# A change to a kernel

A Trainium2 kernel in raw Bass. Each change is traced through the code before it is run; then its result is given, and at the end why.

## The inputs

The reference program's inputs, by name, type and shape:

~~~text
L0_attn_x: float32 [16, 512, 128]
L0_attn_gate_w: float32 [8, 128]
L0_attn_q_w: float32 [128, 128]
L0_attn_k_w: float32 [8, 128, 128]
L0_attn_v_w: float32 [8, 128, 128]
L0_attn_fmq1_w: float32 [16, 16]
L0_attn_fmq2_w: float32 [16, 16]
L0_attn_fmk1_w: float32 [16, 16]
L0_attn_fmk2_w: float32 [16, 16]
L0_attn_norm_w: float32 [16]
L0_attn_o_w: float32 [128, 128]
L0_ffn_lin0_w: float32 [128, 128]
L0_ffn_lin0_b: float32 [128]
L0_ffn_swi1_w1: float32 [128, 128]
L0_ffn_swi1_b1: float32 [128]
L0_ffn_swi1_w2: float32 [128, 128]
L0_ffn_swi1_b2: float32 [128]
L0_ffn_gate_w: float32 [8, 128]
L0_ffn_exp_w1: float32 [8, 128, 128]
L0_ffn_exp_w3: float32 [8, 128, 128]
L0_ffn_exp_w2: float32 [8, 128, 128]
L0_ffn_sh_w1: float32 [128, 256]
L0_ffn_sh_w3: float32 [128, 256]
L0_ffn_sh_w2: float32 [256, 128]
L0_ffn_lin1_w: float32 [128, 128]
L0_ffn_lin1_b: float32 [128]
L0_ffn_swi2_w1: float32 [128, 128]
L0_ffn_swi2_b1: float32 [128]
L0_ffn_swi2_w2: float32 [128, 128]
L0_ffn_swi2_b2: float32 [128]
L0_c: float32 [16, 128]
L0_wmod: float32 [128, 768]
~~~

## The kernel

This version passes the check below. Parts that the changes do not touch are left out, as marked.

~~~python
from contextlib import ExitStack
import concourse.bass as bass
from concourse import mybir
ALU = mybir.AluOpType
ACT = mybir.ActivationFunctionType
AX = mybir.AxisListType
F32 = mybir.dt.float32
F32R = mybir.dt.float32r
BF16 = mybir.dt.bfloat16
U32 = mybir.dt.uint32
I32 = mybir.dt.int32
P = 128
D = 128
NB = 16
S = 512
NT = S // P
TILES = NB * NT
E = 8
TOPA = 2
TOPF = 4
CAP = 256
H = 8
DK = 16
ROW = 2 * D
KV = 3 * P
SUPER = (4, 6, 6)
BLOCKS = tuple(-(-(NT * TOPA * n + E - 1) // 4) * 4 for n in SUPER)
NS = len(SUPER)
B0 = tuple(sum(SUPER[:s]) for s in range(NS + 1))
C0 = tuple(sum(BLOCKS[:s]) for s in range(NS + 1))
NBK = C0[NS]
PAIRS = NBK // 2
SH = 2
EPS = 1e-5
BIG = 1.0e4
LOW = -1.0e30
ZW = 1024
def bcast(ap, shape):
    return ap.to_broadcast(shape) if hasattr(ap, "to_broadcast") else ap.broadcast_to(shape)
def past(eng, semaphore, value):
    if not isinstance(value, int) or value > 0:
        eng.wait_ge(semaphore, value)
def adaln_block(nc, x, gate_wT, q_w, k_w, v_wT, fmT, norm_c, o_wT, lin0, lin0_b, s1w1, s1b1, s1w2, s1b2, fgateT,
                ew1, ew3, ew2, shw1, shw3, shw2, lin1, lin1_b, s2w1, s2b1, s2w2, s2b2, cT, wmod, out):
    ctx = ExitStack()
    with ctx:
        def sb(name, shape, dt=F32):
            return ctx.enter_context(nc.sbuf_tensor(name, shape, dt))
        def sem(name):
            return ctx.enter_context(nc.semaphore(name))
        hs = [nc.dram_tensor(f"routed_rows{s}", [BLOCKS[s] * P, ROW], F32, kind="Internal").ap() for s in range(NS)]
        orow = [nc.dram_tensor(f"attended_rows{s}", [BLOCKS[s] * P, D], F32, kind="Internal").ap() for s in range(NS)]
        gr = nc.dram_tensor("gate_rows", [NB, D], F32, kind="Internal").ap()
        cw = nc.dram_tensor("weight_rows", [NB, E * NT, P], F32, kind="Internal").ap()
        bank = [ctx.enter_context(nc.psum_tensor(f"bank{i}", [P, 512], F32)) for i in range(4)]
        wide = ctx.enter_context(nc.psum_tensor("wide", [P, 4, 512], F32))
        bank += [wide[:, i, :] for i in range(4)]
        PASSES = ((0, 0), (1, 0), (0, 1))
        x_all = sb("x_all", [P, TILES, D])
        hq = sb("hq", [P, TILES, ROW])
        ident = sb("ident", [P, P])
        headm = sb("headm", [P, P])
        parity = sb("parity", [P, 2])
        reach = sb("reach", [P, 2, P])
        column = sb("column", [P, P])
        eslot = sb("eslot", [P, E])
        mods = sb("mods", [P, 6, NB])
# ... lines 68 to 76 left out
        kmask = sb("kmask", [P, NBK])
        erel = sb("erel", [P, NBK])
        carry = sb("carry", [P, NBK])
        expert = sb("expert", [P, NBK], I32)
        pa = ExitStack()
        def pb(name, shape, dt=F32):
            return pa.enter_context(nc.sbuf_tensor(name, shape, dt))
# ... lines 84 to 88 left out
        def kept(name, shape, dt=F32):
            return pp.enter_context(nc.sbuf_tensor(name, shape, dt))
        gst = kept("gst", [P, 2, NT * TOPA, D])
        NV = NT * H + NT
# ... lines 93 to 100 left out
        RT = 4 * NT
# ... lines 102 to 111 left out
        CHUNKS = (2, 4, 4)
        ROWS = tuple(n // c for n, c in zip(BLOCKS, CHUNKS))
# ... lines 114 to 119 left out
        before = wq[:, :, :, :].rearrange("p b e i -> p (b e i)")[:, 0:E * E].rearrange("p (e f) -> p e f", e=E)
        sel127 = logit[:, :, :].rearrange("p t e -> p (t e)")
        slot, first, ends = (wfull[:, :, :].rearrange("q b t -> q (b t)")[:, NBK * i:NBK * i + NBK] for i in range(3))
        which = kept("which", [P, NBK])
# ... lines 124 to 128 left out
        def early(name, shape, dt=F32):
            return ph.enter_context(nc.sbuf_tensor(name, shape, dt))
# ... lines 131 to 146 left out
        selb = early("selb", [P, NT * B0[2], E], BF16)
        selb_late = hq[:, 0, D:ROW].bitcast(BF16).rearrange("p (t e) -> p t e", e=E)
        linT = work[:, 3, 0:2 * P].rearrange("p (a c) -> p a c", c=P)
        def chosen(s0, s1):
            if s0 < 2:
                return selb[:, NT * B0[s0]:NT * B0[s1], :]
            return selb_late[:, NT * (B0[s0] - B0[2]):NT * (B0[s1] - B0[2]), :]
        MASKS = 17 + 2 * NS
        NW0, NW1 = 7, 1 + 6 + 6 + 8
        QUARTER = NB // 4
        NORM = {2: (QUARTER, 2 * QUARTER), 6: (2 * QUARTER, 3 * QUARTER), 10: (3 * QUARTER, NB)}
        COUNT = 5
        CHOOSE, COUNTS, BASES, SEGMENTS = 1, (8,), 11, 15
        TABLE = {1: 17, 2: 34}
        EXPONENT, WEIGHTS = 50, 52
        LINEAR = 60
# ... lines 163 to 175 left out
        s_ch = sem("vector_chain")
# ... lines 177 to 198 left out
        s_last = sem("last_ends_spread")
        s_tab = sem("block_tables_ready")
        s_ws = sem("slot_weights_ready")
        s_lin = sem("linear_kept")
# ... lines 203 to 206 left out
        s_lp = sem("linear_products")
        w1s, w3s, w2s = (hq[:, t:t + (E + SH) // 2, :].rearrange("p t (a c) -> p (t a) c", c=P)
                         for t in range(TILES - 3 * (E + SH) // 2, TILES, (E + SH) // 2))
        s_routed = sem("tiles_routed")
        s_scat = [sem(f"rows_scattered{s}") for s in range(NS)]
        def scatter(pool, t, k):
            s = sum(t >= NT * b for b in B0[1:])
            pool.indirect_dma_start(hs[s], bass.IndirectOffsetOnAxis(idxs[:, t, k:k + 1], 0), hq[:, t, :], None,
                                    bounds_check=BLOCKS[s] * P - 1, oob_is_err=False).then_inc(s_scat[s], 16)
        def newton(dve, link, dev, var, y, t):
            link(dve.reciprocal(y, dev))
            link(dve.tensor_tensor(t, y, y, ALU.mult))
            link(dve.tensor_tensor(t, t, var, ALU.mult))
            link(dve.tensor_scalar(t, t, -0.5, 1.5, ALU.mult, ALU.add))
            link(dve.tensor_tensor(y, y, t, ALU.mult))
        def norm_stats(dve, link, mean, stats, var, t):
            link(dve.tensor_tensor(mean, stats[:, :, 1], stats[:, :, 4], ALU.add))
            link(dve.tensor_scalar(mean, mean, 0.5, None, ALU.mult))
            link(dve.tensor_tensor(t, stats[:, :, 1], stats[:, :, 4], ALU.subtract))
            link(dve.tensor_tensor(t, t, t, ALU.mult))
            link(dve.tensor_scalar(t, t, 0.25, EPS, ALU.mult, ALU.add))
            link(dve.tensor_tensor(var, stats[:, :, 2], stats[:, :, 5], ALU.add))
            link(dve.scalar_tensor_tensor(out=var, in0=var, scalar=1.0 / D, in1=t, op0=ALU.mult, op1=ALU.add))
        def tiles_of(lo, hi):
            return slice(NT * lo, NT * hi)
        def views(s0, s1):
            tiles = tiles_of(B0[s0], B0[s1])
            return [v[:, tiles, :] for v in (tw[0], tw[1], tw[3], tw[2], selp, lg)] + [v[:, tiles] for v in ta]
        count = [0]
        def chained(dve, ins):
            count[0] += 1
            ins.then_inc(s_ch, 1)
            dve.wait_ge(s_ch, count[0])
# ... lines 240 to 265 left out
        def keep_counts(dve, s, ps):
            one, two, upto, t, prod, pos, m, kept, row = views(s, s + 1)
            size = NT * SUPER[s]
            chained(dve, dve.tensor_copy(pos, ps[:, 0:size * E].rearrange("p (t e) -> p t e", e=E)))
            chained(dve, dve.tensor_copy(upto, ps[:, size * E:2 * size * E].rearrange("p (t e) -> p t e", e=E)))
# ... lines 271 to 285 left out
        def indices(dve, s, k):
            one, two, upto, t, prod, pos, m, kept, row = views(s, s + 1)
            chained(dve, dve.tensor_tensor(prod, (one, two)[k], pos, ALU.mult))
            chained(dve, dve.tensor_reduce(row, prod, AX.X, ALU.add))
            chained(dve, dve.tensor_copy(idxs[:, tiles_of(B0[s], B0[s + 1]), k], row))
            if k:
                dve.sem_inc(s_routed, 1)
# ... lines 293 to 306 left out
        def table(dve, s, part):
            nb, nk, nr = SUPER[s], BLOCKS[s], ROWS[s]
            cs = slice(C0[s], C0[s + 1])
            if part < 3 * CHUNKS[s]:
                chunk, step = divmod(part, 3)
                rows_ = slice(C0[s] + chunk * nr, C0[s] + (chunk + 1) * nr)
                within = spare[:, 0:nr * nb * E].rearrange("p (k c) -> p k c", k=nr)
                if step == 0:
# ... lines 315 to 341 left out
            else:
                ps = bank[3][:, 3 * P:3 * P + nk] if s else bank[2][:, 0:nk]
                dve.wait_ge(s_last, s + 1)
                chained(dve, dve.tensor_tensor(erel[:, C0[s] + 1:C0[s + 1]], ps[:, 0:nk - 1],
                                               first[:, C0[s] + 1:C0[s + 1]], ALU.subtract))
                chained(dve, dve.memset(erel[:, C0[s]:C0[s] + 1], -1.0))
                chained(dve, dve.tensor_scalar(carry[:, cs], erel[:, cs], float(P), None, ALU.is_gt))
                dve.sem_inc(s_tab, 1)
        def slot_weights(dve, part):
            one, two, upto, t, prod, pos, m, kept, row = views(0, NS)
# ... lines 352 to 398 left out
        def count_group(pe, s, ps):
            pe.wait_ge(s_selb, min(s, 2) + 1)
            nt = NT * SUPER[s]
            flat = chosen(s, s + 1).rearrange("p t e -> p (t e)")
            for d in range(nt):
                pe.matmul(ps[:, d * E:nt * E], (ones if d else tri)[:, :], flat[:, 0:(nt - d) * E],
                          start=(d == 0), stop=(d == nt - 1), skip_group_check=True)
            for d in range(nt):
                mm = pe.matmul(ps[:, (nt + d) * E:2 * nt * E], ones[:, :], flat[:, 0:(nt - d) * E],
                               start=(d == 0), stop=(d == nt - 1), skip_group_check=True)
            mm.then_inc(s_cnt, 1)
        def routing_sync(sp):
# ... lines 411 to 419 left out
            def zero_rows(s):
                zr = BLOCKS[s] * ROW // ZW
                sp.dma_start(hs[s].rearrange("(p r) w -> p (r w)", p=P)
                             .rearrange("p (r w) -> p r w", w=ZW),
                             zero[:, :, :].to_broadcast([P, zr, ZW])).then_inc(s_z[s], 16)
# ... lines 425 to 439 left out
            sp.wait_ge(s_bound, 1)
            with nc.allow_non_contiguous_dma("gates turned on their way, 8 KB"):
                sp.dma_start(gr.rearrange("b d -> d b"), mods[:, 2, :]).then_inc(s_gr, 16)
            for s in range(NS):
                sp.wait_ge(s_z[s], 16)
            sp.wait_ge(s_gr, 16)
        def routing_gpsimd(pool):
            made = [0]
            def link(ins):
                made[0] += 1
                ins.then_inc(s_mask, 1)
                pool.wait_ge(s_mask, made[0])
# ... lines 452 to 462 left out
            link(pool.affine_select(out=sel127[:, :], in_=sel127[:, :], compare_op=ALU.not_equal, fill=1.0,
                                    base=1 - P, pattern=[[0, P]], channel_multiplier=1))
            link(pool.iota(column[:, :], [[1, P]], base=0, channel_multiplier=0,
                           allow_small_or_imprecise_dtypes=True))
            link(pool.iota(reach[:, :, :], [[0, 2], [1, P]], base=0, channel_multiplier=0,
# ... lines 468 to 470 left out
            for s in range(NS):
                link(pool.iota(slot[:, C0[s]:C0[s + 1]], [[P, BLOCKS[s]]], base=0, channel_multiplier=1,
                               allow_small_or_imprecise_dtypes=True))
                link(pool.iota(first[:, C0[s]:C0[s + 1]], [[P, BLOCKS[s]]], base=0, channel_multiplier=0,
                               allow_small_or_imprecise_dtypes=True))
            link(pool.iota(steps128[:, :], [[P, NT * max(SUPER)]], base=0, channel_multiplier=0,
# ... lines 477 to 508 left out
        def routing_scalar(act):
# ... lines 510 to 518 left out
            def deviation(n, lo, hi):
                act.wait_ge(s_var, n)
                tiles = tiles_of(lo, hi)
                act.activation(ta[1][:, tiles], ta[0][:, tiles], ACT.Sqrt).then_inc(s_sq, 1)
            deviation(1, 0, QUARTER)
            act.wait_ge(s_mods, 1)
            def step(i, u, at):
# ... lines 526 to 529 left out
                if at:
                    act.wait_ge(s_hb, i)
                    act.activation(hq[:, bass.ds((i - 1) * NT, NT), 0:D],
                                   bank[6][:, :].rearrange("p (i d) -> p i d", d=D), ACT.Copy).then_inc(s_hqh, 1)
                if at < NB:
# ... lines 535 to 537 left out
                if at:
                    act.wait_ge(s_qb, i)
                    act.activation(hq[:, bass.ds((i - 1) * NT, NT), D:ROW],
                                   bank[7][:, :].rearrange("p (i d) -> p i d", d=D), ACT.Copy).then_inc(s_hqq, 1)
            def split_weights():
                act.wait_ge(s_wts, 16 * NW1)
                for w, parts in ((w1s, w1p), (w3s, w3p), (w2s, w2p)):
                    act.activation(parts[:, 0, :, :], w[:, :, :], ACT.Copy).then_inc(s_wh, 1)
            for i in range(NB + 1):
# ... lines 547 to 551 left out
                if i in NORM:
                    deviation(2 + list(NORM).index(i), *NORM[i])
        def routing_tensor(pe):
            pe.wait_ge(s_w0, 16 * NW0)
# ... lines 556 to 611 left out
            pe.wait_ge(s_seg, 1)
            pe.matmul(bank[2][:, 0:C0[1]], sel127[:, :], ends[:, 0:C0[1]], start=True, stop=True).then_inc(s_last, 1)
            count_group(pe, 1, wide[:, 1, :])
            pe.wait_ge(s_hqh, NB)
            pe.wait_ge(s_hqq, NB)
            pe.wait_ge(s_lg, NB)
        def routing_vector(dve):
            def link(ins):
                chained(dve, ins)
            def stats_of(b):
                if b % QUARTER == 0:
                    dve.wait_ge(s_x[b // QUARTER], 16)
                for t in range(NT * b, NT * b + NT):
                    dve.bn_stats(stats[:, t, :], x_all[:, t, :]).then_inc(s_ch, 1)
                count[0] += NT
            def norm_of(n, lo, hi):
                tiles = tiles_of(lo, hi)
                dve.wait_ge(s_ch, count[0])
                norm_stats(dve, link, mean[:, tiles], stats[:, tiles, :], ta[0][:, tiles], ta[2][:, tiles])
                dve.sem_inc(s_var, 1)
                dve.wait_ge(s_sq, n)
                newton(dve, link, ta[1][:, tiles], ta[0][:, tiles], rstd[:, tiles], ta[2][:, tiles])
            def bound_gates():
                for j in (2, 5):
                    link(dve.tensor_scalar(sgn[:, :], mods[:, j, :], 0.0, 2.0, ALU.is_ge, ALU.mult))
                    link(dve.tensor_scalar(sgn[:, :], sgn[:, :], -1.0, None, ALU.add))
                    link(dve.tensor_tensor(mods[:, j, :], mods[:, j, :], sgn[:, :], ALU.mult))
                    link(dve.tensor_scalar(mods[:, j, :], mods[:, j, :], 0.25, None, ALU.max))
                    link(dve.tensor_tensor(mods[:, j, :], mods[:, j, :], sgn[:, :], ALU.mult))
# ... lines 641 to 653 left out
            def normalise(b, u):
                past(dve, s_xT, b - 1)
                for k in range(NT):
                    t = b * NT + k
                    ins = dve.tensor_scalar(xh[:, u, k, :], x_all[:, t, :], mean[:, bass.ds(t, 1)],
                                            rstd[:, bass.ds(t, 1)], ALU.subtract, ALU.mult)
                ins.then_inc(s_xh, 1)
            def step(i, u, at):
                if at < NB - 1:
                    normalise(i + 1, 1 - u)
                if at:
                    dve.wait_ge(s_lgp, i)
                    dve.tensor_copy(lg[:, bass.ds((i - 1) * NT, NT), :],
                                    bank[1][:, 0:NT * E].rearrange("p (i e) -> p i e", e=E)).then_inc(s_lg, 1)
                if at < NB:
                    dve.wait_ge(s_q1, i + 1)
                    past(dve, s_qb, i - 1)
                    dve.scalar_tensor_tensor(out=qT[:, u, :], in0=bank[3 + 2 * u][:, :], scalar=DK ** -0.5,
                                             in1=q1s[:, u, :], op0=ALU.mult, op1=ALU.mult).then_inc(s_qf, 1)
            normalise(0, 0)
            for i in range(NB + 1):
# ... lines 675 to 680 left out
                if i in NORM:
                    norm_of(2 + list(NORM).index(i), *NORM[i])
                if i == 4:
                    for part in range(7):
# ... lines 685 to 718 left out
        ph.close()
        h_all = hq[:, :, D:ROW]
        s_os = [sem("attended_stored0"), sem("attended_stored1")]
        s_g = [sem("rows_gathered0"), sem("rows_gathered1")]
# ... lines 723 to 751 left out
        PERIOD, GATHER, CHAIN, ROUTE = 10, 18, 10, 33
        J1 = [C0[1] + 38 + PERIOD * b for b in range(NB)]
        assert all(J1[B0[s]] - GATHER >= C0[s + 1] + 3 for s in range(NS))
        SPREAD = 21
        FIRST_LATE = sum(j - 18 < NBK for j in J1)
        def at(step, slot, batches=NB):
            b, rest = divmod(slot - step - J1[0], PERIOD)
            return b if rest == 0 and 0 <= b < batches else None
        def group(step, slot):
            b = at(step + 16, slot)
            return b // 4 if b is not None and b % 4 == 3 else None
        def gate_row(b):
            return jm[:, b % 2 * P:(b % 2 + 1) * P]
        def gated(b):
            return jm[:, (2 + b % 2) * P:(3 + b % 2) * P]
        def load_gate(sp, b):
            if b >= 2:
                sp.wait_ge(s_ow, b - 1)
            else:
                sp.wait_ge(s_ws, 1)
            sp.dma_start(gate_row(b), gr[b].unsqueeze(0).to_broadcast([P, D])).then_inc(s_gl[b % 2], 16)
        def halves_of(b):
            return gst[:, b % 2, :, :].rearrange("p (i s) d -> p i s d", s=TOPA)
        def post_pool(pool, slot):
            for k in range(NT * TOPA):
                b = at(max(k // 2, k - 2) - GATHER, slot)
                if b is not None:
                    u, s = b % 2, sum(b >= x for x in B0[1:])
                    if k == 0:
                        for i in range(2):
                            pool.wait_ge(s_os[i], 16 * ((C0[s + 1] // 2 + 1 - i) // 2))
                        if b >= 2:
                            pool.wait_ge(s_onT, b - 1)
                        else:
                            pool.wait_ge(s_ws, 1)
                    t = b * NT + k // TOPA
                    pool.indirect_dma_start(gst[:, u, k, :], None, orow[s],
                                            bass.IndirectOffsetOnAxis(idxs[:, t, k % TOPA:k % TOPA + 1], 0),
                                            bounds_check=BLOCKS[s] * P - 1, oob_is_err=False).then_inc(s_g[u], 16)
            b = at(-2, slot)
            if b is not None:
                gv = halves_of(b)
                r = inv[:, 0:NT * H].rearrange("p (i h) -> p i h", h=H)
                pool.wait_ge(s_nc, CHAIN * (b + 1))
                pool.tensor_tensor(gv[:, :, 1, :].rearrange("p i (h d) -> p i h d", d=DK),
                                   gv[:, :, 0, :].rearrange("p i (h d) -> p i h d", d=DK),
                                   r.unsqueeze(3).to_broadcast([P, NT, H, DK]), ALU.mult).then_inc(s_on, 1)
            b = at(-1, slot)
            if b is not None:
                pool.wait_ge(s_gl[b % 2], 16 * (b // 2 + 1))
                if b >= 2:
                    pool.wait_ge(s_y, b - 1)
                pool.tensor_tensor(gated(b), oT[:, :], gate_row(b), ALU.mult).then_inc(s_ow, 1)
# ... lines 805 to 855 left out
            def turn_job(src):
                for i in range(NT):
                    mm = pe.transpose(bank[3][:, i * P:(i + 1) * P], src[:, i, :], ident[:, :])
                return mm
            def by_tile(src):
                return src[:, :].rearrange("p (i d) -> p i d", d=D)
            def product(w, src):
                return pe.matmul(bank[3][:, :], w, src, start=True, stop=True)
# ... lines 864 to 938 left out
                def link(n, ins):
                    ins.then_inc(s_nc, 1)
                    dve.wait_ge(s_nc, CHAIN * b + n)
# ... lines 942 to 957 left out
                def link(n, ins):
                    ins.then_inc(s_rk, 1)
                    dve.wait_ge(s_rk, ROUTE * r + n)
# ... lines 961 to 986 left out
                else:
                    link(32, dve.reciprocal(m, m))
                    if r:
                        dve.wait_ge(s_wt, r)
                    link(33, dve.tensor_tensor(wq[:, :, :, :].rearrange("p b e i -> p b i e"),
                                               ex[:, :, :].rearrange("p (b i) e -> p b i e", i=NT),
                                               m.rearrange("p (b i) -> p b i", i=NT).unsqueeze(3)
                                               .to_broadcast([P, 4, NT, E]), ALU.mult))
            b = at(-8, slot)
            if b is not None:
                dve.wait_ge(s_gw, 2 * b + 2)
                gv = halves_of(b)
                dve.tensor_tensor(gv[:, :, 0, :], gv[:, :, 0, :], gv[:, :, 1, :], ALU.add).then_inc(s_gs, 1)
            b = at(-6, slot)
            if b is not None:
                v = var[:, 0:NT * H]
                dve.wait_ge(s_gq, b + 1)
                dve.tensor_reduce(v.rearrange("p (i h) -> p i h", h=H),
                                  halves_of(b)[:, :, 1, :].rearrange("p i (h d) -> p i h d", d=DK), AX.X,
                                  ALU.add).then_inc(s_cc, 1)
                dve.wait_ge(s_cc, 2 * b + 1)
                dve.tensor_scalar(v, v, 1.0 / DK, EPS, ALU.mult, ALU.add).then_inc(s_cc, 1)
                dve.wait_ge(s_cc, 2 * b + 2)
            b = at(3, slot)
            if b is not None:
                dve.wait_ge(s_x2, b + 1)
                for i in range(NT):
                    ins = dve.bn_stats(bst[:, i, :], x_all[:, b * NT + i, :])
                ins.then_inc(s_ne, 1)
                dve.wait_ge(s_ne, 2 * b + 1)
                for i in range(NT):
                    ins = dve.bn_aggr(mv[:, i, :], bst[:, i, :])
                ins.then_inc(s_ne, 1)
                dve.wait_ge(s_ne, 2 * b + 2)
                dve.tensor_scalar(var[:, NT * H:NV], mv[:, :, 1], EPS, None, ALU.add).then_inc(s_nv, 1)
                dve.wait_ge(s_nv, b + 1)
            for step, ops in ((-6, (1, 4)), (-5, (4, 8)), (-4, (8, CHAIN + 1))):
                b = at(step, slot, NB + 1)
                if b is not None:
                    invert(b, *ops)
                    if step == -4 and b:
                        dve.scalar_tensor_tensor(out=offset[:, :], in0=mv[:, :, 0], scalar=-1.0,
                                                 in1=inv[:, NT * H:NV], op0=ALU.mult,
                                                 op1=ALU.mult).then_inc(s_no, 1)
            for part in range(1, 12):
                r = group(part, slot)
                if r is not None:
                    route(r, part)
        def store_weights(sp, r):
            sp.wait_ge(s_wc, r + 1)
            sp.dma_start(cw[4 * r:4 * r + 4].rearrange("b q t -> q b t"), wrow[:, :, :]).then_inc(s_cw, 16)
        s_cb = [sem("weight_rows_loaded0"), sem("weight_rows_loaded1")]
        def rows_of(u, lo, hi):
            return hq[:, (u * E + lo) * NT:(u * E + hi) * NT, 0:D]
        def load_weights(sp, b):
            if b % 4 == 0:
                sp.wait_ge(s_cw, 16 * (b // 4 + 1))
            sp.dma_start(rows_of(1 - b % 2, 0, E),
                         cw[b].unsqueeze(0).to_broadcast([P, E * NT, P])).then_inc(s_cb[b % 2], 16)
        ph = ExitStack()
        def tb(name, shape, dt=F32):
            return ph.enter_context(nc.sbuf_tensor(name, shape, dt))
        rows = tb("rows", [P, 3, 2, ROW])
        k1s = tb("k1s", [P, 2, P])
        vx = tb("vx", [P, 6, H, 2 * DK])
        turned = tb("turned", [P, 3, 2, 2, P])
        kx = tb("kx", [P, 2, 2, 2 * P])
        att = tb("att", [P, 2, 4, 2 * P])
        sh = tb("sh", [P, 2, P])
        kf, km, qm, sm = (hq[:, 4 * i:4 * i + 4, 0:D] for i in range(4))
        assert NT * B0[1] >= 16
        oTs = tb("oTs", [P, 2 * P])
        ob = tb("ob", [P, 2, 2, D])
        s_ld = [sem(f"rows_loaded{i}") for i in range(3)]
        s_t = sem("rows_turned")
        s_te = sem("turned_copied")
        s_kv = sem("k_v_products")
        s_ve = sem("k1_v_copied")
        s_vz = sem("first_state_zero")
        s_vx = sem("zeros_between")
        s_kf = sem("k_features")
        s_km = sem("k_features_masked")
        s_kt = sem("k_turned")
        s_kx = sem("k_heads_split")
        s_qm = sem("q_masked")
        s_s = sem("scores_ready")
        s_a = sem("scores_masked")
        s_st = sem("states_ready")
        s_sh = sem("states_masked")
        s_sm = sem("states_summed")
        s_o = sem("attended")
        s_oc = sem("attended_copied")
        s_ot = sem("attended_turned")
        s_oe = sem("attended_rows_ready")
        def here(g):
            return 0 <= g < PAIRS
        def is_block(n):
            return 0 <= n < NBK
        ITERATIONS = range(-6, NBK)
        def attention_gpsimd(pool):
            sent = [NT * TOPA * B0[1]]
            def scatters(n):
                for s in range(1, NS):
                    lo, hi = NT * TOPA * B0[s], NT * TOPA * B0[s + 1]
                    begin, end = max(C0[s - 1] - 6, 0), C0[s] - 14
                    while lo <= sent[0] < hi and (sent[0] - lo) * (end - begin) <= (n - begin) * (hi - lo):
                        if sent[0] == lo:
                            pool.wait_ge(s_routed, min(s, 2) + 1)
                            pool.wait_ge(s_z[s], 16)
                        scatter(pool, sent[0] // TOPA, sent[0] % TOPA)
                        sent[0] += 1
            for n in ITERATIONS:
                if n > 0:
                    pool.wait_ge(s_a, n)
                post_pool(pool, n)
                scatters(n)
            assert sent[0] == NT * TOPA * NB
        def attention_sync(sp):
            hv = [t.rearrange("(g a p) w -> g p a w", a=2, p=P) for t in hs]
            ov = [t.rearrange("(g a p) d -> g p a d", a=2, p=P) for t in orow]
            def part(g):
                s = sum(2 * g >= c for c in C0[1:])
                return s, g - C0[s] // 2
            def load(g):
                s, i = part(g)
                if i == 0:
                    sp.wait_ge(s_scat[s], 16 * NT * TOPA * SUPER[s])
                if g >= 3:
                    sp.wait_ge(s_t, g - 2)
                sp.dma_start(rows[:, g % 3, :, :], hv[s][i]).then_inc(s_ld[g % 3], 16)
            def store(g):
                sp.wait_ge(s_oe, g + 1)
                s, i = part(g)
                sp.dma_start(ov[s][i], ob[:, g % 2, :, :]).then_inc(s_os[g % 2], 16)
            for g in range(3):
                load(g)
            for h in range(-3, PAIRS):
                if 3 <= h + 6 < PAIRS:
                    load(h + 6)
                if here(h):
                    store(h)
                b = at(-18, 2 * h)
                if b is not None:
                    load_gate(sp, b)
                if 2 * h == J1[3] + 38:
                    store_weights(sp, 0)
                    load_weights(sp, 0)
        def attention_scalar(act):
            def keep_turned(g):
                act.wait_ge(s_t, g + 1)
                if g >= 3:
                    act.wait_ge(s_s, 2 * g - 4)
                    act.wait_ge(s_qm, 2 * g - 4)
                act.activation(turned[:, g % 3, :, :, :].rearrange("p k a c -> p (k a c)"), bank[0][:, :],
                               ACT.Copy).then_inc(s_te, 1)
            def keep_products(n):
                act.wait_ge(s_kv, n + 1)
                if n >= 2:
                    act.wait_ge(s_kf, n - 1)
                act.activation(k1s[:, n % 2, :], bank[1][:, 0:P], ACT.Copy)
                if n >= 6:
                    act.wait_ge(s_o, n - 5)
                act.activation(vx[:, n % 6, :, 0:DK], bank[1][:, P:2 * P].rearrange("q (h d) -> q h d", d=DK),
                               ACT.Copy).then_inc(s_ve, 1)
            def split_heads(g):
                act.wait_ge(s_kt, g + 1)
                if g >= 2:
                    act.wait_ge(s_s, 2 * g - 2)
                for par in range(2):
                    ins = act.activation(kx[:, g % 2, par, :], bank[0][:, 0:2 * P], ACT.Copy,
                                         scale=parity[:, par:par + 1])
                ins.then_inc(s_kx, 1)
            def mask_k(n):
                if n in C0:
                    act.wait_ge(s_tab, C0.index(n) + 1)
                act.wait_ge(s_kf, n + 1)
                if n >= 4:
                    act.wait_ge(s_st, n - 3)
                act.activation(km[:, n % 4, :], kf[:, n % 4, :], ACT.Copy,
                               scale=kmask[:, n:n + 1]).then_inc(s_km, 1)
            def keep_outputs(g):
                act.wait_ge(s_o, 2 * g + 2)
                if g:
                    act.wait_ge(s_ot, g)
                act.activation(oTs[:, :], bank[2][:, 0:2 * P], ACT.Copy).then_inc(s_oc, 1)
            def output_rows(g):
                act.wait_ge(s_ot, g + 1)
                act.wait_ge(s_kt, min(g + 3, PAIRS))
                if g >= 2:
                    act.wait_ge(s_os[g % 2], 16 * (g // 2))
                act.activation(ob[:, g % 2, :, :].rearrange("p a d -> p (a d)"), bank[0][:, 2 * P:4 * P],
                               ACT.Copy).then_inc(s_oe, 1)
# ... lines 1179 to 1191 left out
            def exponent(n):
                if n == EXPONENT:
                    act.wait_ge(s_e0, 3)
                    act.activation(wslot[:, :, 1], wslot[:, :, 1], ACT.Exp).then_inc(s_e1, 1)
            act.wait_ge(s_vx, 1)
            for n in ITERATIONS:
                h, odd = divmod(n, 2)
                if odd and here(h):
                    keep_outputs(h)
                if is_block(n + 4):
                    mask_k(n + 4)
                if is_block(n + 5):
                    keep_products(n + 5)
                if not odd and here(h + 3):
# ... lines 1206 to 1214 left out
        def attention_tensor(pe):
            place = [pe.alloc_register(f"expert{i}") for i in range(4)]
            def turn(g):
                pe.wait_ge(s_ld[g % 3], 16 * (g // 3 + 1))
                if g:
                    pe.wait_ge(s_te, g)
                if g >= 2:
                    pe.wait_ge(s_kx, g - 1)
# ... lines 1223 to 1229 left out
            def keys_values(n):
                if n in C0:
                    pe.wait_ge(s_tab, C0.index(n) + 1)
                if n % 4 == 0:
                    pe.load(place, expert[0:1, n:n + 4])
                w = pe.snap(place[n % 4], min_val=0, max_val=(E - 1) * KV)
                pe.wait_ge(s_te, n // 2 + 1)
                if n:
                    pe.wait_ge(s_kf, n)
                pe.matmul(bank[1][:, 0:KV], turned[:, n // 2 % 3, 0, n % 2, :], kvw[:, bass.ds(w, KV)], start=True,
                          stop=True).then_inc(s_kv, 1)
            def turn_k(g):
                pe.wait_ge(s_te, min(g + 2, PAIRS))
                for n in (2 * g, 2 * g + 1):
                    pe.wait_ge(s_kf, n + 1)
                    mm = pe.transpose(bank[0][:, n % 2 * P:(n % 2 + 1) * P], kf[:, n % 4, :], ident[:, :])
                mm.then_inc(s_kt, 1)
            def turn_outputs(g):
                pe.wait_ge(s_oc, g + 1)
                pe.wait_ge(s_te, min(g + 4, PAIRS))
                for a in range(2):
                    mm = pe.transpose(bank[0][:, (2 + a) * P:(3 + a) * P], oTs[:, a * P:(a + 1) * P], ident[:, :])
                mm.then_inc(s_ot, 1)
            def scores(n):
                pe.wait_ge(s_kx, n // 2 + 1)
                if n:
                    pe.wait_ge(s_a, n)
                a = n % 2
                for par in range(2):
                    for p in range(4):
                        r = slice(32 * p, 32 * p + 32)
                        mm = pe.matmul(wide[:, p, par * P:(par + 1) * P], kx[r, n // 2 % 2, par, a * P:(a + 1) * P],
                                       turned[r, n // 2 % 3, 1, a, :], start=True, stop=True)
                mm.then_inc(s_s, 1)
            def last_ends(n):
                for s in range(1, NS):
                    if n == TABLE[s] + 3 * CHUNKS[s] + 2:
                        pe.wait_ge(s_seg, s + 1)
                        pe.wait_ge(s_tab, s)
                        if s == 1:
                            pe.wait_ge(s_kc, NS - 2)
                        pe.matmul(bank[3][:, 3 * P:3 * P + BLOCKS[s]], sel127[:, :], ends[:, C0[s]:C0[s + 1]],
                                  start=True, stop=True).then_inc(s_last, 1)
            def counts(n):
                for s in range(2, NS):
                    if n == COUNTS[s - 2]:
                        count_group(pe, s, bank[3])
            def linear(n):
                if n == LINEAR:
                    pe.wait_ge(s_wts, 16 * NW1)
                    pe.wait_ge(s_ws, 1)
                    pe.wait_ge(s_tab, NS)
                    pe.transpose(bank[3][:, 0:P], mat[:, 0, :], ident[:, :])
                    pe.transpose(bank[3][:, P:2 * P], mat[:, 3, :], ident[:, :]).then_inc(s_lt, 1)
# ... lines 1284 to 1294 left out
            def states(m):
                if m:
                    pe.wait_ge(s_sh, m)
                pe.wait_ge(s_kf, min(m + 3, NBK))
                pe.wait_ge(s_km, m + 1)
                pe.wait_ge(s_ve, m + 1)
                pe.matmul(bank[1][:, 3 * P:4 * P], km[:, m % 4, :], vx[:, m % 6, :, 0:DK], start=True,
                          stop=True).then_inc(s_st, 1)
            def carried(n):
                if n >= 2:
                    pe.wait_ge(s_oc, n // 2)
                pe.wait_ge(s_sm, n)
                pe.wait_ge(s_qm, n + 1)
                pe.matmul(bank[2][:, n % 2 * P:(n % 2 + 1) * P], sm[:, (n + 3) % 4, :], qm[:, n % 4, :],
                          start=(n % 2 == 0), stop=True, skip_group_check=True)
            def attend(n):
                pe.wait_ge(s_a, n + 1)
                v = vx[:, n % 6, :, :].rearrange("q h c -> q (h c)")
                for par in range(2):
                    for p in range(4):
                        mm = pe.matmul(bank[2][32 * p:32 * p + 32, n % 2 * P:(n % 2 + 1) * P],
                                       v[:, (4 * p + par) * DK:(4 * p + par + 2) * DK],
                                       att[:, n % 2, p, par * P:(par + 1) * P], start=False, stop=True,
                                       skip_group_check=True)
                mm.then_inc(s_o, 1)
            for n in ITERATIONS:
                h, odd = divmod(n, 2)
                if is_block(n + 1):
                    scores(n + 1)
                if is_block(n):
                    attend(n)
                if is_block(n + 2):
                    states(n + 2)
                if is_block(n + 5):
                    keys_values(n + 5)
                if not odd and here(h + 3):
                    turn(h + 3)
                if odd and here(h):
                    turn_outputs(h)
                if odd and here(h + 2):
                    turn_k(h + 2)
                last_ends(n)
                counts(n)
                linear(n)
                post_pe(pe, n)
                if is_block(n + 1):
                    carried(n + 1)
        def attention_vector(dve):
            def k_features(n):
                dve.wait_ge(s_ve, n + 1)
                if n >= 4:
                    dve.wait_ge(s_kt, (n - 4) // 2 + 1)
                    dve.wait_ge(s_km, n - 3)
                dve.tensor_tensor(kf[:, n % 4, :], bank[1][:, 2 * P:3 * P], k1s[:, n % 2, :],
                                  ALU.mult).then_inc(s_kf, 1)
            def mask_scores(n):
                dve.wait_ge(s_s, n + 1)
                if n >= 2:
                    dve.wait_ge(s_o, n - 1)
                dve.scalar_tensor_tensor(out=att[:, n % 2, :, :],
                                         in0=reach[:, :, :].rearrange("p a c -> p (a c)").unsqueeze(1)
                                         .to_broadcast([P, 4, 2 * P]),
                                         scalar=endrel[:, n:n + 1], in1=wide[:, :, 0:2 * P],
                                         op0=ALU.is_lt, op1=ALU.mult).then_inc(s_a, 1)
            def mask_states(m):
                dve.wait_ge(s_st, m + 1)
                if m >= 2:
                    dve.wait_ge(s_sm, m - 1)
                dve.tensor_tensor(sh[:, m % 2, :], bank[1][:, 3 * P:4 * P], headm[:, :],
                                  ALU.mult).then_inc(s_sh, 1)
            def sum_state(n):
                dve.wait_ge(s_sh, n + 1)
                dve.wait_ge(s_sm, n)
                if n >= 4:
                    dve.wait_ge(s_o, n - 3)
                dve.scalar_tensor_tensor(out=sm[:, n % 4, :], in0=sm[:, (n + 3) % 4, :], scalar=carry[:, n:n + 1],
                                         in1=sh[:, n % 2, :], op0=ALU.mult, op1=ALU.add).then_inc(s_sm, 1)
            def mask_q(n):
                dve.wait_ge(s_te, n // 2 + 1)
                if n >= 4:
                    dve.wait_ge(s_o, n - 3)
                dve.scalar_tensor_tensor(out=qm[:, n % 4, :], in0=column[:, :], scalar=erel[:, n:n + 1],
                                         in1=turned[:, n // 2 % 3, 1, n % 2, :], op0=ALU.is_lt,
                                         op1=ALU.mult).then_inc(s_qm, 1)
            dve.wait_ge(s_scat[0], 16 * NT * TOPA * SUPER[0])
            dve.memset(sm[:, 3, :], 0.0).then_inc(s_vz, 1)
            dve.wait_ge(s_vz, 1)
            for n in ITERATIONS:
                h, odd = divmod(n, 2)
                if is_block(n + 1):
                    mask_scores(n + 1)
                if is_block(n + 2):
                    mask_q(n + 2)
                if is_block(n + 5):
                    k_features(n + 5)
                if is_block(n + 2):
                    mask_states(n + 2)
                    sum_state(n + 2)
                late_tables(dve, n)
                post_freed(dve, n)
                post_dve(dve, n)
        ph.close()
        ph = ExitStack()
        hp = tb("hp", [P, 2, 2, S], F32R)
        s_hh = sem("hidden_high_part")
        s_hl = sem("hidden_parts")
        def parts_of(b):
            u = b % 2
            high, low = (hp[:, u, k, :].rearrange("p (i d) -> p i d", d=D) for k in range(2))
            return h_all[:, b * NT:(b + 1) * NT, :], high, low
        def high_part(pool, b):
            h, high, low = parts_of(b)
            pool.wait_ge(s_h2, b + 1)
            pool.tensor_copy(high, h).then_inc(s_hh, 1)
        def low_part(pool, b):
            h, high, low = parts_of(b)
            pool.wait_ge(s_hh, b + 1)
            pool.tensor_tensor(low, h, high, ALU.subtract).then_inc(s_hl, 1)
        RING = 3
        eg, ep = (kvw[:, i * RING * S:(i + 1) * RING * S].rearrange("p (r t) -> p r t", t=S) for i in range(2))
        epp = tb("epp", [P, RING, 2, S], F32R)
        ys = tb("ys", [P, S])
        tg = tb("tg", [P, S])
        t2 = tb("t2", [P, S])
        t3 = tb("t3", [P, S])
        fin = tb("fin", [P, 2, NT, D])
        NU = E + SH
        UNITS = NB * NU
        BEHIND = 3
        SUM, T2, T3, T4 = 2, 3, 5, 8
        gate_bank = (bank[1], bank[2])
        up_bank = (bank[4], bank[5], bank[6])
        s_eg = sem("expert_products")
        s_es = sem("expert_gate")
        s_eu = sem("expert_gate_weighted")
        s_ep = sem("expert_hidden")
        s_eh = sem("expert_hidden_high")
        s_el = sem("expert_hidden_low")
        s_ey = sem("expert_sum_parts")
        s_yk = sem("expert_sum_copied")
        s_t2 = sem("tail_gate_product")
        s_t2c = sem("tail_gate")
        s_t3 = sem("tail_up_product")
        s_t3c = sem("tail_hidden")
        s_t4 = sem("tail_scaled")
        s_t5 = sem("tail_turned")
        s_fin = sem("result_ready")
        s_out = [sem("result_stored0"), sem("result_stored1")]
        def experts_gpsimd(pool):
            pool.wait_ge(s_o, NBK - 1)
            for b in range(2):
                high_part(pool, b)
                low_part(pool, b)
            for k in range(UNITS):
                b, n = divmod(k, NU)
                if n < E:
                    if n == 0:
                        pool.wait_ge(s_cb[b % 2], 16 * (b // 2 + 1))
                    pool.wait_ge(s_es, k + 1)
                    g = eg[:, k % RING, :].rearrange("p (i t) -> p i t", t=P)
                    pool.tensor_tensor(g, g, rows_of(1 - b % 2, n, n + 1), ALU.mult).then_inc(s_eu, 1)
                post_pool(pool, NBK + k)
                if n == 5 and 0 < b < NB - 1:
# ... lines 1458 to 1461 left out
        def experts_sync(sp):
            ov = out.rearrange("b (i p) d -> b p i d", p=P)
            sp.wait_ge(s_o, NBK)
            load_weights(sp, 1)
            for b in range(NB):
# ... lines 1467 to 1491 left out
            def down(k):
                b, n = divmod(k, NU)
                pe.wait_ge(s_el, k + 1)
                if n == 0 and b:
                    pe.wait_ge(s_yk, b)
                for wk, hk in PASSES:
                    mm = pe.matmul(bank[0][:, :], w2p[:, wk, n, :], epp[:, k % RING, hk, :],
                                   start=(n + wk + hk == 0), stop=(n == NU - 1 and hk == 1))
                mm.then_inc(s_ey, 1)
            def tail(b, n):
                if n == T2:
                    pe.wait_ge(s_yk, b + 1)
                    pe.matmul(bank[7][:, :], mat[:, 4, :], ys[:, :], start=True, stop=True).then_inc(s_t2, 1)
                elif n == T3:
                    pe.wait_ge(s_t2c, b + 1)
                    pe.matmul(bank[7][:, :], mat[:, 5, :], ys[:, :], start=True, stop=True).then_inc(s_t3, 1)
                elif n == T4:
                    pe.wait_ge(s_t4, b + 1)
                    for i in range(NT):
                        mm = pe.transpose(bank[7][:, i * P:(i + 1) * P], t3[:, i * P:(i + 1) * P], ident[:, :])
                    mm.then_inc(s_t5, 1)
# ... lines 1513 to 1522 left out
            def tail(b, n):
                if n == SUM:
                    act.wait_ge(s_ey, NU * b + NU)
                    act.activation(ys[:, :], bank[0][:, :], ACT.Copy).then_inc(s_yk, 1)
                elif n == T2 + 1:
                    act.wait_ge(s_t2, b + 1)
                    act.activation(tg[:, :], bank[7][:, :], ACT.Silu, bias=bias[:, 4:5]).then_inc(s_t2c, 1)
                elif n == T3 + 2:
                    act.wait_ge(s_t3c, b + 1)
                    act.activation(t3[:, :], t2[:, :], ACT.Copy, scale=mods[:, 5, b:b + 1]).then_inc(s_t4, 1)
# ... lines 1533 to 1548 left out
            def tail(b, n):
                if n == T3 + 1:
                    dve.wait_ge(s_t3, b + 1)
                    dve.wait_ge(s_t2c, b + 1)
                    dve.scalar_tensor_tensor(out=t2[:, :], in0=bank[7][:, :], scalar=bias[:, 5:6], in1=tg[:, :],
                                             op0=ALU.add, op1=ALU.mult).then_inc(s_t3c, 1)
                elif n == T4 + 1:
                    dve.wait_ge(s_t5, b + 1)
                    if b >= 2:
                        dve.wait_ge(s_out[b % 2], 16 * (b // 2))
                    dve.tensor_tensor(fin[:, b % 2, :, :], bank[7][:, :].rearrange("p (i d) -> p i d", d=D),
                                      x_all[:, b * NT:(b + 1) * NT, :], ALU.add).then_inc(s_fin, 1)
# ... lines 1561 to 1580 left out
            def _(sp):
                routing_sync(sp)
                attention_sync(sp)
                experts_sync(sp)
            @block.gpsimd
            def _(pool):
                routing_gpsimd(pool)
                attention_gpsimd(pool)
                experts_gpsimd(pool)
            @block.scalar
            def _(act):
                routing_scalar(act)
                attention_scalar(act)
                experts_scalar(act)
            @block.tensor
            def _(pe):
                routing_tensor(pe)
                attention_tensor(pe)
                experts_tensor(pe)
            @block.vector
            def _(dve):
                routing_vector(dve)
                attention_vector(dve)
                experts_vector(dve)
        pp.close()
        pa.close()
def kernel(**inputs):
# ... lines 1608 to 1613 left out
    laid = {
        "x": a["attn_x"], "gate_wT": t(a["attn_gate_w"]), "q_w": a["attn_q_w"], "k_w": a["attn_k_w"],
        "v_wT": t(a["attn_v_w"]),
        "fmT": np.stack([np.tile(t(a[f"attn_fm{n}_w"]), (8, 8)) for n in ("q1", "q2", "k1", "k2")]),
        "norm_c": col(np.tile(a["attn_norm_w"], 8)), "o_wT": t(a["attn_o_w"]),
# ... lines 1619 to 1627 left out
    for name, v in laid.items():
        arrays[f"in_{name}"] = np.ascontiguousarray(v)
        args[name] = nc.dram_tensor(f"in_{name}", v.shape, mybir.dt.from_np(v.dtype), kind="ExternalInput").ap()
    args["out"] = nc.dram_tensor("out_0", (NB, S, D), F32, kind="ExternalOutput").ap()
# ... lines 1632 to 1635 left out
~~~

## The check

Each version is built for the chip and then run in the instruction-level simulator with its race detector on. The run must end, and the outputs must be finite and agree with the reference within bounds. A version can fail by a data race, a semaphore race, a deadlock, NaN or inf, wrong values, a read of memory that it has not written, or a refusal by the build. The simulator fills memory that was never written with NaN and refuses most reads of bytes that still belong to an earlier tile.

## Change 1, to the kernel above

~~~diff
--- before.py
+++ after.py
@@ -1054,6 +1054,7 @@
         att = tb("att", [P, 2, 4, 2 * P])
         sh = tb("sh", [P, 2, P])
         kf, km, qm, sm = (hq[:, 4 * i:4 * i + 4, 0:D] for i in range(4))
+        live = hq[:, 0:2, D:ROW]
         assert NT * B0[1] >= 16
         oTs = tb("oTs", [P, 2 * P])
         ob = tb("ob", [P, 2, 2, D])
@@ -1069,6 +1070,7 @@
         s_kt = sem("k_turned")
         s_kx = sem("k_heads_split")
         s_qm = sem("q_masked")
+        s_lv = sem("live_positions")
         s_s = sem("scores_ready")
         s_a = sem("scores_masked")
         s_st = sem("states_ready")
@@ -1095,7 +1097,20 @@
                             pool.wait_ge(s_z[s], 16)
                         scatter(pool, sent[0] // TOPA, sent[0] % TOPA)
                         sent[0] += 1
+            def mask_q(n):
+                if n in C0:
+                    pool.wait_ge(s_tab, C0.index(n) + 1)
+                pool.wait_ge(s_te, n // 2 + 1)
+                if n >= 4:
+                    pool.wait_ge(s_o, n - 3)
+                pool.tensor_scalar(live[:, n % 2, :], column[:, :], erel[:, n:n + 1], None,
+                                   ALU.is_lt).then_inc(s_lv, 1)
+                pool.wait_ge(s_lv, n + 1)
+                pool.tensor_tensor(qm[:, n % 4, :], live[:, n % 2, :], turned[:, n // 2 % 3, 1, n % 2, :],
+                                   ALU.mult).then_inc(s_qm, 1)
             for n in ITERATIONS:
+                if is_block(n + 2):
+                    mask_q(n + 2)
                 if n > 0:
                     pool.wait_ge(s_a, n)
                 post_pool(pool, n)
@@ -1369,13 +1384,6 @@
                     dve.wait_ge(s_o, n - 3)
                 dve.scalar_tensor_tensor(out=sm[:, n % 4, :], in0=sm[:, (n + 3) % 4, :], scalar=carry[:, n:n + 1],
                                          in1=sh[:, n % 2, :], op0=ALU.mult, op1=ALU.add).then_inc(s_sm, 1)
-            def mask_q(n):
-                dve.wait_ge(s_te, n // 2 + 1)
-                if n >= 4:
-                    dve.wait_ge(s_o, n - 3)
-                dve.scalar_tensor_tensor(out=qm[:, n % 4, :], in0=column[:, :], scalar=erel[:, n:n + 1],
-                                         in1=turned[:, n // 2 % 3, 1, n % 2, :], op0=ALU.is_lt,
-                                         op1=ALU.mult).then_inc(s_qm, 1)
             dve.wait_ge(s_scat[0], 16 * NT * TOPA * SUPER[0])
             dve.memset(sm[:, 3, :], 0.0).then_inc(s_vz, 1)
             dve.wait_ge(s_vz, 1)
@@ -1383,8 +1391,6 @@
                 h, odd = divmod(n, 2)
                 if is_block(n + 1):
                     mask_scores(n + 1)
-                if is_block(n + 2):
-                    mask_q(n + 2)
                 if is_block(n + 5):
                     k_features(n + 5)
                 if is_block(n + 2):
~~~

### Trace

1. The hunks in order.
   - `live = hq[:, 0:2, D:ROW]` is a new SBUF view, the right halves of `hq` tiles 0 and 1.
   - `s_lv` is a new semaphore.
   - `attention_gpsimd` gains `mask_q(n)`: a wait on `s_tab` at n in `C0`, waits on `s_te` and `s_o`, a `tensor_scalar` into `live[:, n % 2, :]` (`s_lv` +1), a wait on `s_lv`, and a `tensor_tensor` into `qm[:, n % 4, :]` (`s_qm` +1). It is called at the head of each iteration for block n+2.
   - `attention_vector` loses its `mask_q` definition.
   - `attention_vector` loses its call.

2. The sizes. `SUPER = (4, 6, 6)`, so 8·4+7 = 39 rounds to 40 and 8·6+7 = 55 rounds to 56. `BLOCKS = (40, 56, 56)`, `C0 = (0, 40, 96, 152)`, `B0 = (0, 4, 10, 16)`, `NBK = 152`. The iterations run from -6 to 151, and the new calls cover blocks 0 (at n = -2) to 151 (at n = 149).

3. Are the operands legal for the engine? `column`, `erel`, `live`, `turned` and `qm` are all SBUF, and no PSUM operand appears. The Trainium skill's GPSIMD page forbids PSUM to this engine, so nothing is refused on that ground. Both operations are elementwise on the same partitions. The second reads what the first wrote, after `pool.wait_ge(s_lv, n + 1)`, and the count is right: one increment per block, from block 0.

4. Do the inputs exist before the first read? Block 0 waits `s_tab` ≥ 1, which follows the `erel` and `carry` writes through `chained`. Blocks 40 and 96 wait 2 and 3. `turned` is covered by `s_te` ≥ n//2+1. Its reuse is held by `act.wait_ge(s_qm, 2 * g - 4)` in `keep_turned`, and `s_qm` now comes from the new writer. `column` is made earlier on the same engine and linked through `s_mask`. These reads close.

5. Does `qm` get overwritten early? Block n reuses the slot of n-4; `pool.wait_ge(s_o, n - 3)` means `attend(n-4)` is complete. `carried(n-4)` is issued on the tensor queue before that `attend`, and the tensor page states that matmuls complete in program order. The first write into `hq` tile space is also after the first scatters: `s_te` follows `turn(0)`, `s_ld`, and `load(0)`, which waits `s_scat[0]` for 16·4·2·4 = 512. This closes.

6. Can the new queue position deadlock? In iteration n the engine issues `qm` for n+2 before waiting `s_a` ≥ n, while the tensor engine's `carried(n+1)` needs `s_qm` ≥ n+2, that is block n+1, issued at iteration n-1. For the last output wait of super 0, `post_pool` first waits at slot 78-18 = 60, when blocks up to 62 already have `qm`; the stores it needs are of blocks below 40. The `s_tab` wait for block 40 comes at iteration 38, while table 1 is scheduled from 17 with its ends product at 17+6+2 = 25 (`CHUNKS[1]` is 4, so 17+12+2 = 31). No cycle shows in the printed lines.

7. Who else owns `live`'s bytes? `selb_late = hq[:, 0, D:ROW].bitcast(BF16)` is the right half of tile 0, exactly `live[:, 0, :]`. `chosen(2, 3)` takes 24 tiles of 8 bf16 values, 192 values or 384 of the 512 bytes. `live[:, 0, :]` writes all 512 for each even block.

8. When is `selb_late` live? The body of `choose` and its call are left out; `CHOOSE = 1` and `COUNTS = (8,)` are printed. The reader is printed: `counts(n)` at n = 8 calls `count_group(pe, 2, bank[3])`, which waits `s_selb` ≥ 3 and feeds `chosen(2, 3)` as the moving operand.

9. Is the read ordered against the new writes? In iteration 8 the tensor engine issues `attend(8)`, which raises `s_o` to 9, then later `counts(8)`. The write for block 12 (even, half 0) is issued at iteration 10, after waits `s_a` ≥ 9, `s_te` ≥ 7 and `s_o` ≥ 9. All can be met with `attend(8)` done and the count's matmuls still running: `attend(9)`, which would show them complete, raises `s_o` only to 10. `s_cnt`, the count's own signal, is not waited for in `mask_q`. The read for super 2 and the write for block 12 are therefore unordered.

10. Earlier blocks are no better. Blocks 4, 6, 8 and 10 write half 0 at iterations 2 to 8, with only `s_te`, `s_o`, `s_a` and the wait on `s_lv`. None of these names `s_selb`. The selection must be written before the count can read it, so either those writes are unordered with the vector engine's write, or they land over it and the count reads comparison bits as selections.

11. Later use of the same halves: `h_all = hq[:, :, D:ROW]`. `experts_gpsimd` reads batch 0 of it as tiles 0 to 3 in `parts_of(0)`, after `s_h2`. Its writer is left out, but batch 0's post steps centre on `J1[0]` = 78, while `live` is rewritten to block 151. A second clash over tiles 0 and 1 looks likely, unresolved for its exact slot.

12. Weighing: the operands, `qm` handshakes and queue order hold. The aliasing of `live[:, 0, :]` with `selb_late` does not. The printed read at n = 8 and the block-12 write have no order, which the race detector should flag before any output comparison. Wrong finite values from spoiled counts are the second possibility, since the overwritten bits are 0.0 and 1.0. The forecast is a data race in SBUF.

Verdict before the run: it fails with a data race (chance of passing: 3 in 100).

### Result

The version failed with a data race.

~~~text
RaceCondition: Single-core race (core 0)
WRITE(hq) without proper synchronization with prior op READ(hq) which is Pool instruction #100, but this WRITE is only synchronized with Pool instructions through #85.
Prior Instruction I-786 :  PL TensorTensor wait:S[live_positions]>=11 out=[dt.float32@hq_set+2560:[[16384, 128], [1, 128]]] in=[dt.float32@hq_set+128:[[16384, 128], [1, 128]], dt.float32@turned_set+1280:[[1536, 128], [1, 128]]] op=AluOpType.mult  update:S[q_masked]++1
Current Instruction I-17433 : DVE TensorTensor wait:S[vector_chain]>=219 out=[dt.bfloat16@hq_set+256:[[32768, 128], [1, 192]]] in=[dt.float32@gst_set+320:[[2048, 128], [1, 192]], dt.float32@gst_set+832:[[2048, 128], [1, 192]]] op=AluOpType.add  update:S[vector_chain]++1
~~~

## Trying a fix

Step 10 found this: instruction I-786 is block 10's product (`live_positions` >= 11), reading `live[:, 0, :]` at `hq_set+128`; I-17433 is the vector write of `selb_late` over those bytes. The mask needs unshared bytes; block n's own `qm` slot, already guarded, also avoids step 11's `h_all`.

~~~diff
--- before.py
+++ after.py
@@ -1055,5 +1055,4 @@
         sh = tb("sh", [P, 2, P])
         kf, km, qm, sm = (hq[:, 4 * i:4 * i + 4, 0:D] for i in range(4))
-        live = hq[:, 0:2, D:ROW]
         assert NT * B0[1] >= 16
         oTs = tb("oTs", [P, 2 * P])
@@ -1104,8 +1103,8 @@
                 if n >= 4:
                     pool.wait_ge(s_o, n - 3)
-                pool.tensor_scalar(live[:, n % 2, :], column[:, :], erel[:, n:n + 1], None,
+                pool.tensor_scalar(qm[:, n % 4, :], column[:, :], erel[:, n:n + 1], None,
                                    ALU.is_lt).then_inc(s_lv, 1)
                 pool.wait_ge(s_lv, n + 1)
-                pool.tensor_tensor(qm[:, n % 4, :], live[:, n % 2, :], turned[:, n // 2 % 3, 1, n % 2, :],
+                pool.tensor_tensor(qm[:, n % 4, :], qm[:, n % 4, :], turned[:, n // 2 % 3, 1, n % 2, :],
                                    ALU.mult).then_inc(s_qm, 1)
             for n in ITERATIONS:
~~~

The mask and product now both use `qm[:, n % 4, :]`, so nothing touches the right halves. The earlier first write is still after `s_o` >= n-3, which orders `carried(n-4)` before it; `s_lv` orders the product, and `carried(n)` waits for `s_qm`. No memory or count is added, and the second operation overwrites its own input at identical addresses. The remaining risk is an order that left-out lines took from the vector engine's former waits, which seems small. Chance of passing: 88 in 100.

The patched version passed the check.

The run confirms that holding the comparison in `qm` leaves no race that the check finds; the patched version was not run on a chip. It cures the fault without added waits and gives up nothing of the move. No other printed place needs mending. The forecast's "nothing touches the right halves" is false: `selb_late` and `h_all` still lie there, and only `mask_q` has left them. The message bears out that the Vector write fills `selb_late`: 192 bf16 values from `hq_set+256` are the 24 tiles of `chosen(2, 3)`, and they start at the byte where `live[:, 0, :]` starts.

## Why change 1 failed

The deciding rule, from the message, is that a write must be synchronised with the prior read of the same bytes. The Vector add was ordered after Pool only through #85, short of the read. Before the change the lines needed no such order: the vector engine's `mask_q` compared and multiplied in one instruction, wrote only `qm` and never touched the right halves. A chip could be harmed too: the Trainium skill's architecture page says that engines run in parallel and that unsynchronised access to the same memory is a real hazard.

The trace in hindsight. The forecast of a data race was right. Step 7 decided it by finding the shared bytes, and step 10 by setting block 10's write against the vector engine's; the reported pair has block 10's read in place of that write. Step 10's either-or is false, since it leaves out writes that are ordered before the vector engine's write, which do no harm. The Vector write is synchronised with Pool through #85, and if the scatters count as Pool instructions, block 4's two lie at least 23 before #100 (12 for the masks of blocks 5 to 10, 11 scatters in iterations 2 to 7) and are among those. Step 6 first writes "17+6+2 = 25" and corrects it to 31 in the same sentence. Step 9's pair, the count's read against block 12's write, is not the one reported, and no run confirms or refutes it. Step 11's clash with `h_all` rests on a left-out writer; the patched version has no `live` and so neither clash.

To carry over. When a change takes a scratch view inside a shared buffer, list every other view of the same bytes, bitcast ones included, and find what orders each of their accesses with each new one, wherever at least one of the two writes.
